# A change to a kernel

A Trainium2 kernel in Tile for eight cores. Each change is traced through the code before it is run; then its result is given, and at the end why.

## The inputs

The reference program's inputs, by name, type and shape, before any split over the cores:

~~~text
x: bfloat16 [8, 512, 32, 32]
L0_conv_gn_w: bfloat16 [512]
L0_conv_gn_b: bfloat16 [512]
L0_conv_qkv_w: bfloat16 [1536, 512]
L0_conv_qkv_b: bfloat16 [1536]
L0_conv_proj_w: bfloat16 [512, 512]
L0_conv_proj_b: bfloat16 [512]
L1_conv_gn_w: bfloat16 [512]
L1_conv_gn_b: bfloat16 [512]
L1_conv_wq: bfloat16 [512, 512]
L1_conv_bq: bfloat16 [512]
L1_conv_wk: bfloat16 [512, 512]
L1_conv_bk: bfloat16 [512]
L1_conv_wv: bfloat16 [512, 512]
L1_conv_bv: bfloat16 [512]
L1_conv_wp: bfloat16 [512, 512]
L1_conv_bp: bfloat16 [512]
~~~

## The kernel

This version passes the check below. Parts that the changes do not touch are left out, as marked.

~~~python
import contextlib
import ml_dtypes
import numpy as np
from concourse import mybir
import concourse.bass as bass
from concourse.replica_groups import get_cc_xor_peer_info
from concourse.kernels.custom_comms.mesh import tile_mesh_allgather_device
F32 = mybir.dt.float32
BF16 = mybir.dt.bfloat16
I32 = mybir.dt.int32
I16 = mybir.dt.int16
ALU = mybir.AluOpType
ACTF = mybir.ActivationFunctionType
AX = mybir.AxisListType
EN = mybir.EngineType
G8 = [list(range(8))]
MAGIC = 12582912.0
EPS = 1e-5
R_LO, R_HI = 1e-30, 1e20
BLK = 256
NB = 4
BLOCKS = [256] * 4
SENDS = [(b, (c, c + 1)) for b in range(3) for c in (0, 2)] + [(3, (c,)) for c in range(4)]
UNITS = [(j, n0) for j in range(4) for n0 in range(0, 1024, 256)]
STEPS = [(u, s2) for u in UNITS for s2 in range(4)]
def input_shard_spec():
    c8 = ("core_a", "core_b", "hbm")
    return {
        "x": (c8, None, None, None),
        "L1_conv_wk": (None, c8),
        "L1_conv_wp": (c8, None),
    }
class Consts:
    pass
def setup_consts(tc, pool):
    nc = tc.nc
    K = Consts()
    idn = np.eye(128, dtype=np.float32)
    grp = np.kron(np.eye(8, dtype=np.float32), np.ones((16, 16), dtype=np.float32)) / 16.0
    K.tab = pool.tile([128, 256], F32, name="ctab")
# ... lines 41 to 44 left out
    K.idb = pool.tile([128, 128], BF16, name="idb")
# ... lines 46 to 51 left out
    K.tab2 = pool.tile([128, 134], F32, name="ctab2")
# ... lines 53 to 56 left out
    K.onesb = pool.tile([128, 128], BF16, name="onesb")
    K.onesf = pool.tile([128, 128], F32, name="onesf")
    K.e0 = pool.tile([128, 128], BF16, name="e0")
    K.grph = pool.tile([128, 128], F32, name="grph")
    nc.gpsimd.tensor_scalar(K.grph[:], K.grp, 0.5, None, op0=ALU.mult)
    return K
def fill_consts(tc, K):
    nc = tc.nc
    nc.gpsimd.dma_start(out=K.tab2[:], in_=K.tab2_src[:, :])
    nc.gpsimd.memset(K.onesb[:], 1.0)
    nc.gpsimd.memset(K.onesf[:], 1.0)
    nc.gpsimd.memset(K.e0[:], 0.0)
    nc.gpsimd.memset(K.e0[0:1, :], 1.0)
def gather_stats(tc, sp, st, n, tag):
    allst = sp.tile([128, 8, 2 * n], F32, name=f"allst{tag}")
    tile_mesh_allgather_device(tc, allst[:], st[:], "R p f -> S p R f", replica_groups=G8)
    return allst
def quant_params(tc, K, sp, ps, allst, n, tag):
    nc = tc.nc
    w = 2 * n
    red = sp.tile([128, w], F32, name=f"red{tag}")
    nc.vector.tensor_reduce(red[:], allst[:].rearrange("p r f -> p f r"), axis=AX.X, op=ALU.max)
    pt = ps.tile([128, 512], F32, name="pt", tag="ps")
    nc.tensor.transpose(pt[0:w, 0:128], red[:], K.idf)
    gm = sp.tile([w, 1], F32, name=f"gm{tag}")
    nc.vector.tensor_reduce(gm[:], pt[0:w, 0:128], axis=AX.X, op=ALU.max)
    yield
    pb = ps.tile([128, 512], F32, name="pb", tag="ps")
# ... lines 85 to 89 left out
    scale = sp.tile([128, n], F32, name=f"scale{tag}")
    inv = sp.tile([128, n], F32, name=f"inv{tag}")
    hi = sp.tile([128, n], F32, name=f"hi{tag}")
# ... lines 93 to 95 left out
    zr = sp.tile([128, n], F32, name=f"zr{tag}")
    lo = sp.tile([128, n], F32, name=f"lo{tag}")
# ... lines 98 to 102 left out
def group_affine_fast(tc, K, sp, pg, stats, avg, w, b, tag):
    nc = tc.nc
    for i, st in enumerate(stats):
        if i == len(stats) - 1:
            yield
        if isinstance(st, tuple):
            sl, mat, st = st
        else:
            sl, mat = slice(0, 8), avg
        nc.tensor.matmul(pg[:, sl], lhsT=mat, rhs=st, start=i == 0, stop=i == len(stats) - 1, skip_group_check=True)
    yield
    pgv = pg[:, 0:8].rearrange("p (t s) -> p t s", s=2)
    mean = sp.tile([128, 4], F32, name=f"mean{tag}")
    m2 = sp.tile([128, 4], F32, name=f"m2{tag}")
    var = sp.tile([128, 4], F32, name=f"var{tag}")
    mw = sp.tile([128, 4], F32, name=f"mw{tag}")
    rstd = sp.tile([128, 4], F32, name=f"rstd{tag}")
    sc = sp.tile([128, 4], F32, name=f"gsc{tag}")
    bi = sp.tile([128, 4], F32, name=f"gbi{tag}")
    nc.scalar.activation(m2[:], pgv[:, :, 0], ACTF.Square)
    nc.vector.tensor_copy(mean[:], pgv[:, :, 0])
    nc.vector.scalar_tensor_tensor(var[:], pgv[:, :, 1], EPS, m2[:], op0=ALU.add, op1=ALU.subtract)
    nc.vector.tensor_tensor(mw[:], mean[:], w, op=ALU.mult)
    nc.scalar.activation(var[:], var[:], ACTF.Ln)
    nc.scalar.activation(rstd[:], var[:], ACTF.Exp, scale=-0.5)
    nc.vector.tensor_tensor(bi[:], rstd[:], mw[:], op=ALU.mult)
    nc.vector.tensor_tensor(sc[:], rstd[:], w, op=ALU.mult)
    nc.vector.tensor_tensor(bi[:], b, bi[:], op=ALU.subtract)
    yield sc, bi
def global_minmax(tc, K, sp, ps, st, n, tag):
    nc = tc.nc
    w = 2 * n
    allst = sp.tile([128, 8, w], F32, name=f"allst{tag}")
    tile_mesh_allgather_device(tc, allst[:], st[:], "R p f -> S p R f", replica_groups=G8)
    red = sp.tile([128, w], F32, name=f"red{tag}")
    nc.vector.tensor_reduce(red[:], allst[:].rearrange("p r f -> p f r"), axis=AX.X, op=ALU.max)
    pt = ps.tile([128, 512], F32, name="pt", tag="ps")
    nc.tensor.transpose(pt[0:w, 0:128], red[:], K.idf)
    gm = sp.tile([w, 1], F32, name=f"gm{tag}")
    nc.vector.tensor_reduce(gm[:], pt[0:w, 0:128], axis=AX.X, op=ALU.max)
    dg = sp.tile([w, w], F32, name=f"dg{tag}")
    nc.vector.tensor_scalar(dg[:], K.idf[0:w, 0:w], gm[:, 0:1], 0.0, op0=ALU.mult, op1=ALU.max)
    pb = ps.tile([128, 512], F32, name="pb", tag="ps")
    nc.tensor.matmul(pb[:, 0:w], lhsT=K.onesf[0:w, :], rhs=dg[:], start=True, stop=True)
    mm = sp.tile([128, w], F32, name=f"mm{tag}")
    nc.vector.tensor_copy(mm[:], pb[:, 0:w])
    scale = sp.tile([128, n], F32, name=f"scale{tag}")
    inv = sp.tile([128, n], F32, name=f"inv{tag}")
    hi = sp.tile([128, n], F32, name=f"hi{tag}")
# ... lines 152 to 154 left out
    zr = sp.tile([128, n], F32, name=f"zr{tag}")
# ... lines 156 to 159 left out
def group_affine(tc, K, sp, ps, mv, w, b, tag):
    nc = tc.nc
    pg = ps.tile([128, 512], F32, name="pg", tag="ps")
    nc.tensor.matmul(pg[:, 0:8], lhsT=K.grp, rhs=mv[:].rearrange("p t s -> p (t s)"), start=True, stop=True)
    gs = sp.tile([128, 4, 2], F32, name=f"gs{tag}")
    nc.vector.tensor_copy(gs[:], pg[:, 0:8].rearrange("p (t s) -> p t s", s=2))
    var = sp.tile([128, 4], F32, name=f"var{tag}")
# ... lines 167 to 169 left out
    rstd = sp.tile([128, 4], F32, name=f"rstd{tag}")
    nc.scalar.activation(rstd[:], var[:], ACTF.Exp, scale=-0.5)
    sc = sp.tile([128, 4], F32, name=f"gsc{tag}")
    bi = sp.tile([128, 4], F32, name=f"gbi{tag}")
# ... lines 174 to 177 left out
def body_safe(tc, ins, outs, K):
    safe = True
    nc = tc.nc
    PX = "s" if safe else "f"
    out = outs[0]
    PSUM = bass.MemoryType.PSUM
    big = tc.tile_pool(name=PX + "persist", bufs=1)
    with big as pp, tc.tile_pool(name=PX + "psc", bufs=2, space=PSUM) as psc, tc.tile_pool(
        name=PX + "ps", bufs=4, space=PSUM
    ) as ps:
        x1 = [pp.tile([128, 1024], F32, name=f"x1_{t}") for t in range(4)]
        fold = pp.tile([128, 8, 8, 64], BF16, name="fold")
        cols = pp.tile([128, 44], F32, name="cols")
        sm = pp
        st2 = pp.tile([128, 4, 2, 2], F32, name="st2")
        rall = pp.tile([128, 64], F32, name="rall")
        with tc.tile_pool(name=PX + "p1", bufs=1) as p1:
            xt = [p1.tile([128, 1024], BF16, name=f"xt{t}") for t in range(4)]
# ... lines 196 to 198 left out
            wn = [p1.tile([128, 4, 512], BF16, name=f"wn{i}") for i in range(3)]
# ... lines 200 to 204 left out
            vec = p1.tile([40, 128], BF16, name="vec")
# ... lines 206 to 223 left out
            vbc = p1.tile([128, 512], BF16, name="vbc")
# ... lines 225 to 228 left out
            pwn = p1.tile([128, 4, 512], BF16, name="pwn")
            nc.sync.dma_start(out=pwn[:], in_=ins["L0_conv_proj_w"].rearrange("(t p) c -> p t c", p=128))
            w1q = p1.tile([128, 4, 512], BF16, name="w1q")
            nc.sync.dma_start(out=w1q[:], in_=ins["L1_conv_wq"].rearrange("(t p) c -> p t c", p=128))
            w1v = p1.tile([128, 4, 512], BF16, name="w1v")
            nc.sync.dma_start(out=w1v[:], in_=ins["L1_conv_wv"].rearrange("(t p) c -> p t c", p=128))
            w1k = p1.tile([128, 4, 64], BF16, name="w1k")
            nc.sync.dma_start(out=w1k[:], in_=ins["L1_conv_wk"].rearrange("(t p) c -> p t c", p=128))
            w1p = p1.tile([64, 512], BF16, name="w1p")
            nc.sync.dma_start(out=w1p[:], in_=ins["L1_conv_wp"][:, :])
            pv = ps.tile([128, 512], BF16, name="pv", tag="ps")
# ... lines 240 to 242 left out
            bvec = p1.tile([128, 8], BF16, name="bvec")
            nc.scalar.copy(bvec[:], pv[:, 28:36])
            mv = sm.tile([128, 4, 2], F32, name="mv")
            for t in range(4):
                bs = p1.tile([128, 2, 6], F32, name=f"bs{t}")
# ... lines 248 to 250 left out
            m2 = sm.tile([128, 4], F32, name="m2")
# ... lines 252 to 254 left out
            h = [p1.tile([128, 1024], BF16, name=f"h{t}") for t in range(4)]
# ... lines 256 to 262 left out
            wT = [p1.tile([128, 4, 512], BF16, name=f"wT{i}") for i in range(3)]
            pT = p1.tile([128, 4, 512], BF16, name="pT")
            def transpose_w(dst, src, k, eng):
                pw = ps.tile([128, 512], BF16, name="pw", tag="ps")
                for j in range(4):
                    nc.tensor.transpose(pw[:, j * 128 : (j + 1) * 128], src[:, j, k * 128 : (k + 1) * 128], K.idb[:])
                if eng == "act":
                    nc.scalar.copy(dst[:, k, :], pw[:])
                else:
                    nc.vector.tensor_copy(dst[:, k, :], pw[:])
# ... lines 273 to 275 left out
            raw = [[p1.tile([128, 1024], BF16, name=f"raw{i}_{j}") for j in range(4)] for i in range(2)]
            st = sm.tile([128, 4], F32, name="stqk")
            for i in range(2):
                mx = p1.tile([128, 1024], BF16, name=f"mx{i}")
                mn = p1.tile([128, 1024], BF16, name=f"mn{i}")
                cb = (cqb, ckb)[i]
                for j in range(4):
                    pq = psc.tile([128, 1024], F32, name="pq", tag="sc")
# ... lines 284 to 306 left out
            escale = sm.tile([128, 1], F32, name="escale")
# ... lines 308 to 312 left out
            vraw = p1.tile([128, 8, 512], BF16, name="vraw")
            vmx = p1.tile([128, 512], BF16, name="vmx")
            vmn = p1.tile([128, 512], BF16, name="vmn")
            for s in range(8):
                pvv = ps.tile([128, 512], F32, name="pvv", tag="ps")
# ... lines 318 to 326 left out
            stv = sm.tile([128, 2], F32, name="stv")
# ... lines 328 to 330 left out
            q = [p1.tile([128, 1024], BF16, name=f"q{j}") for j in range(4)]
            kp = [p1.tile([128, 1024], BF16, name=f"kp{hd}") for hd in range(8)]
# ... lines 333 to 335 left out
            with tc.tile_pool(name=PX + "y", bufs=2) as yp:
                for j in range(4):
                    for i in (1, 0):
                        y = yp.tile([128, 1024], F32, name="y", tag="y")
# ... lines 340 to 346 left out
                va = p1.tile([128, 8, 8, 65], BF16, name="va")
                nc.gpsimd.memset(va[:, :, :, 64:65], 1.0)
                for s2 in range(4):
                    y = yp.tile([128, 1024], F32, name="y", tag="y")
# ... lines 351 to 363 left out
                w1pT = p1.tile([128, 4, 64], BF16, name="w1pT")
                pp_ = ps.tile([128, 512], BF16, name="pp_", tag="ps")
# ... lines 366 to 368 left out
                fmine = p1.tile([128, 8, 64], BF16, name="fmine")
                fbm = p1.tile([1, 2, 64], BF16, name="fbm")
                pf = ps.tile([128, 512], F32, name="pf", tag="ps")
                for kind in range(2):
                    L, R = ((w1q, w1k), (w1v, w1pT))[kind]
# ... lines 374 to 383 left out
                pf2 = ps.tile([128, 512], F32, name="pf2", tag="ps")
                for kind in range(2):
                    R = (w1k, w1pT)[kind]
# ... lines 387 to 398 left out
                fbp = p1.tile([128, 2, 64], BF16, name="fbp")
                fbg = p1.tile([128, 2, 8, 64], BF16, name="fbg")
# ... lines 401 to 405 left out
                pc = ps.tile([128, 512], F32, name="pc", tag="ps")
# ... lines 407 to 415 left out
                fcol = pp.tile([128, 8], F32, name="fcol")
                nc.vector.tensor_copy(fcol[:], pc[:, 0:8])
                nc.vector.tensor_tensor(fcol[:, 4:8], fcol[:, 4:8], cbp, op=ALU.add)
            with tc.tile_pool(name=PX + "att", bufs=2) as ap:
                PT = {}
                av = {}
                def scores_fast(u, s):
                    j, n = divmod(u, 2)
                    if s == 0:
                        PT[u] = ap.tile([128, 8, 2, 512], BF16, name="PT", tag="PT")
                    pq = psc.tile([128, 2, 512], F32, name="pq", tag="sc")
# ... lines 427 to 435 left out
                def scores_safe(u, c):
                    j, n = divmod(u, 2)
                    if c == 0:
                        PT[u] = ap.tile([128, 8, 2, 512], BF16, name="PT", tag="PT")
                    h2, tt = divmod(c, 4)
                    t = n * 4 + tt
                    pq = psc.tile([128, 1024], F32, name="pq", tag="sc")
# ... lines 443 to 451 left out
                def softmax_rows_T(pq, scale_ap, imm, dst):
                    rm = ap.tile([128, 1], F32, name="rm", tag="rm")
# ... lines 454 to 458 left out
                    pr = ap.tile([128, 1024], BF16, name="pr", tag="pr")
                    nc.scalar.activation(pr[:], pq[:], ACTF.Exp, bias=rm[:, 0:1], scale=scale_ap if imm is None else imm)
                    pt = ps.tile([128, 8, 128], BF16, name="ptr", tag="ps")
# ... lines 462 to 464 left out
                def av_chunk(u, c):
# ... lines 466 to 468 left out
                    if tt == 0:
                        av[u, h2] = ps.tile([128, 4, 65], F32, name="av", tag="ps")
# ... lines 471 to 480 left out
                def av_norm(u, h2):
                    if h2 == 0:
                        asb[u] = ap.tile([128, 4, 2, 64], BF16, name="asb", tag="asb")
                    a = av[u, h2]
                    rr = rall[:, (u * 2 + h2) * 4 : (u * 2 + h2) * 4 + 4]
                    nc.vector.reciprocal(rr, a[:, :, 64])
                    nc.vector.tensor_tensor(asb[u][:, :, h2, :], a[:, :, 0:64], rr.unsqueeze(2).broadcast_to([128, 4, 64]), op=ALU.mult)
                def proj_unit(u):
                    j, n = divmod(u, 2)
                    pt = ps.tile([128, 512], BF16, name="pta", tag="ps")
                    for tt in range(4):
                        nc.tensor.transpose(pt[:, tt * 128 : (tt + 1) * 128], asb[u][:, tt].rearrange("p h c -> p (h c)"), K.idb[:])
                    aT = ap.tile([128, 512], BF16, name="aT", tag="aT")
                    nc.vector.tensor_scalar(aT[:], pt[:], sv[:, 0:1], None, op0=ALU.mult)
                    for o in range(4):
                        pj = ps.tile([128, 512], F32, name="pj", tag="ps")
# ... lines 497 to 500 left out
                        else:
                            nc.vector.scalar_tensor_tensor(xs, pj[:], 1.0, xs, op0=ALU.mult, op1=ALU.add, accum_out=st2[:, o, n, 0:1])
                            junk = ap.tile([128, 512], BF16, name="junk", tag="junk")
# ... lines 504 to 519 left out
        mv1 = sm.tile([128, 4, 2], F32, name="mv1")
# ... lines 521 to 523 left out
        with tc.tile_pool(name=PX + "l1", bufs=1) as lp, tc.tile_pool(name=PX + "l1b", bufs=2) as lb:
            recv = [lp.tile([128, 8, 4, BLK], BF16, name=f"recv{b}") for b in range(NB)]
            h1 = [lp.tile([128, 1024], BF16, name=f"h1_{t}") for t in range(4)]
# ... lines 527 to 533 left out
            g = [lp.tile([128, 1024], BF16, name=f"g{t}") for t in range(4)]
            for i in range(4):
                pq = psc.tile([128, 1024], F32, name="pq", tag="sc")
# ... lines 537 to 549 left out
            vp = lp.tile([128, 8, 512], BF16, name="vp")
            for m in range(8):
                pvv = ps.tile([128, 512], F32, name="pvv", tag="ps")
# ... lines 553 to 567 left out
            fl = lp.tile([128, 2 * NB + 2], F32, name="fl")
            def l1_scores(b):
                P1[b] = lb.tile([128, 8, BLK], BF16, name="P1", tag="P1")
                n0 = b * BLK
                if not safe:
                    for mq in range(2):
                        pq = psc.tile([128, 4, BLK], F32, name="pq", tag="sc")
# ... lines 575 to 585 left out
                else:
                    for nt in range(BLK // 128):
                        nn = n0 + nt * 128
                        pq = psc.tile([128, 1024], F32, name="pq", tag="sc")
# ... lines 590 to 598 left out
                        rm = lb.tile([128, 1], F32, name="rm", tag="rm")
                        nc.vector.tensor_reduce(rm[:], pq[:], axis=AX.X, op=ALU.max)
                        nc.vector.tensor_scalar(rm[:], rm[:], -SC1, None, op0=ALU.mult)
                        pr = lb.tile([128, 1024], BF16, name="pr", tag="pr")
                        nc.scalar.activation(pr[:], pq[:], ACTF.Exp, bias=rm[:, 0:1], scale=SC1)
                        pt = ps.tile([128, 8, 128], BF16, name="ptr", tag="ps")
# ... lines 605 to 607 left out
                f4 = lb.tile([128, 4, BLK], BF16, name="f4", tag="f4")
# ... lines 609 to 611 left out
                rinv[b] = (lb.tile([128, BLK], F32, name="rinv", tag="rinv"), f4)
            def l1_out(b):
                n0 = b * BLK
                ri, f4 = rinv[b]
                pz = ps.tile([128, 512], F32, name="pz", tag="ps")
                nc.tensor.matmul(pz[:, 0:BLK], lhsT=K.onesb[:], rhs=f4[:, 0], start=True, stop=True)
                nc.vector.reciprocal(ri[:], pz[:, 0:BLK])
                ot = lb.tile([128, 4, BLK], BF16, name="ot", tag="ot")
                for cc2 in range(2):
                    po = ps.tile([128, 2, BLK], F32, name="po", tag="ps")
# ... lines 622 to 627 left out
                    tmp = lb.tile([128, 2, BLK], F32, name="tmp", tag="tmp")
# ... lines 629 to 644 left out
def body_fast(tc, ins, outs, K):
    nc = tc.nc
    out = outs[0]
    PSUM = bass.MemoryType.PSUM
    with tc.manual_schedule(engines={EN.PE, EN.Activation, EN.DVE}), tc.tile_pool(name="persist", bufs=1) as pp, tc.tile_pool(
        name="psc", bufs=2, space=PSUM
    ) as psc:
        x1 = [pp.tile([128, 1024], F32, name=f"x1_{t}") for t in range(4)]
        fold = pp.tile([128, 8, 8, 64], BF16, name="fold")
        colsG = pp.tile([128, 8], F32, name="colsG")
        colsA = pp.tile([128, 8], F32, name="colsA")
        colsB = pp.tile([128, 24], F32, name="colsB")
        fcol = pp.tile([128, 8], F32, name="fcol")
        st2 = pp.tile([128, 4, 4, 2], F32, name="st2")
        rall = pp.tile([128, 64], F32, name="rall")
# ... lines 660 to 663 left out
        warm = pp.tile([128, 512], BF16, name="warm")
        nc.vector.memset(warm[:], 0.0)
        def warm_pe(n):
            pw = psc.tile([128, 1024], F32, name="pwarm", tag="sc")
            for _ in range(n):
                nc.tensor.matmul(pw[:, 0:512], lhsT=warm[:, 0:128], rhs=warm[:], start=True, stop=True)
        with tc.tile_pool(name="p1", bufs=1) as p1, tc.tile_pool(name="ring", bufs=17) as rp, contextlib.ExitStack() as stack:
            raw = [[p1.tile([128, 1024], BF16, name=f"raw{i}_{j}") for j in range(4)] for i in range(2)]
            vraw = p1.tile([128, 8, 512], BF16, name="vraw")
            q = [p1.tile([128, 1024], BF16, name=f"q{j}") for j in range(4)]
            kp = [p1.tile([128, 1024], BF16, name=f"kp{hd}") for hd in range(4)]
            va = p1.tile([128, 8, 8, 65], BF16, name="va")
            pT = p1.tile([128, 4, 512], BF16, name="pT")
            fmine = p1.tile([128, 8, 64], BF16, name="fmine")
            fbp = p1.tile([128, 2, 64], BF16, name="fbp")
            fbg = p1.tile([128, 2, 8, 64], BF16, name="fbg")
            def quant1(y, src, inv, eng="dve"):
                if eng == "act":
                    nc.scalar.activation(y, src, ACTF.Copy, scale=inv)
                else:
                    nc.vector.tensor_scalar(y, src, inv, None, op0=ALU.mult)
            def quant2(dst, y, lo, hi):
                nc.vector.tensor_scalar(dst, y, hi, lo, op0=ALU.min, op1=ALU.max)
            p0 = stack.enter_context(tc.tile_pool(name="p0", bufs=1))
            ap = stack.enter_context(tc.tile_pool(name="att", bufs=2))
            with tc.tile_pool(name="ps", bufs=4, space=PSUM) as ps:
                xt = [p0.tile([128, 1024], BF16, name=f"xt{t}") for t in range(4)]
# ... lines 691 to 693 left out
                wn = [p0.tile([128, 4, 512], BF16, name=f"wn{i}") for i in range(3)]
                wv_ = ins["L0_conv_qkv_w"].rearrange("(j h t c) k -> t h c j k", h=2, t=3, c=64)
                vecG = p0.tile([8, 128], BF16, name="vecG")
                vecA = p0.tile([8, 128], BF16, name="vecA")
                vecB = p0.tile([24, 128], BF16, name="vecB")
                qb = ins["L0_conv_qkv_b"].rearrange("(j h t c) -> t j h c", h=2, t=3, c=64)
                def load_rows(dst, i, r):
                    d = dst[i * 4 : i * 4 + 4, :]
                    if len(r.shape) == 3:
                        d = d.rearrange("p (h c) -> p h c", h=2)
                    nc.gpsimd.dma_start(out=d, in_=r)
                def row4(name):
                    return ins[name].rearrange("(a b) -> a b", b=128)
# ... lines 707 to 714 left out
                vbc = p0.tile([128, 512], BF16, name="vbc")
# ... lines 716 to 723 left out
                w1q = p0.tile([128, 4, 512], BF16, name="w1q")
                nc.sync.dma_start(out=w1q[:], in_=ins["L1_conv_wq"].rearrange("(t p) c -> p t c", p=128))
                w1k = p0.tile([128, 4, 64], BF16, name="w1k")
                nc.sync.dma_start(out=w1k[:], in_=ins["L1_conv_wk"].rearrange("(t p) c -> p t c", p=128))
                w1p = p0.tile([64, 512], BF16, name="w1p")
                nc.sync.dma_start(out=w1p[:], in_=ins["L1_conv_wp"][:, :])
                w1v = p0.tile([128, 4, 512], BF16, name="w1v")
                nc.sync.dma_start(out=w1v[:], in_=ins["L1_conv_wv"].rearrange("(t p) c -> p t c", p=128))
                pwn = p0.tile([128, 4, 512], BF16, name="pwn")
# ... lines 733 to 735 left out
                wT = [p0.tile([128, 4, 512], BF16, name=f"wT{i}") for i in range(3)]
                def transpose_w_pe(src, k):
                    pw = ps.tile([128, 512], BF16, name="pw", tag="ps")
                    for j in range(4):
                        nc.tensor.transpose(pw[:, j * 128 : (j + 1) * 128], src[:, j, k * 128 : (k + 1) * 128], K.idb[:])
                    return pw
                def transpose_w(dst, src, k):
                    pw = transpose_w_pe(src, k)
                    nc.scalar.copy(dst[:, k, :], pw[:])
                def transpose_vec(vec, n):
                    pv = ps.tile([128, 512], BF16, name="pv", tag="ps")
                    nc.tensor.transpose(pv[:, 0:n], vec[:], K.idb[0:n, 0:n])
                    return pv
                mv = pp.tile([128, 4, 2], F32, name="mv")
                junk = p0.tile([128, 1024], BF16, name="junk0")
                mvh = pp.tile([128, 2], F32, name="mvh")
                for t in (0, 2, 3):
                    bs = p0.tile([128, 2, 6], F32, name=f"bs{t}")
# ... lines 754 to 766 left out
                pg = ps.tile([128, 512], F32, name="pg", tag="ps")
# ... lines 768 to 793 left out
                h = [p0.tile([128, 1024], BF16, name=f"h{t}") for t in range(4)]
# ... lines 795 to 798 left out
                stp = pp.tile([128, 4, 4], F32, name="stp")
                nc.vector.memset(stp[:, 1:4:2, 3:4], 0.0)
                def minmax_tree(mx, mn, w, cx, cn):
                    while w > 256:
                        w //= 2
                        nc.vector.tensor_tensor(mx[:, 0:w], mx[:, 0:w], mx[:, w : 2 * w], op=ALU.max)
                        nc.vector.tensor_tensor(mn[:, 0:w], mn[:, 0:w], mn[:, w : 2 * w], op=ALU.min)
                    nc.vector.tensor_reduce(cx, mx[:, 0:w], axis=AX.X, op=ALU.max)
                    nc.vector.tensor_reduce(cn, mn[:, 0:w], axis=AX.X, op=ALU.min, negate=True)
                def project_qk(i, between):
                    mx = p0.tile([128, 1024], BF16, name="mx", tag="mx")
                    mn = p0.tile([128, 1024], BF16, name="mn", tag="mn")
                    cb = (cqb, ckb)[i]
                    for j in range(4):
                        r = raw[i][j]
                        if i == 0 and j == 3:
                            for n in range(2):
                                sl = slice(n * 512, n * 512 + 512)
                                ph = ps.tile([128, 512], F32, name="ph", tag="ps")
# ... lines 818 to 827 left out
                        pq = psc.tile([128, 1024], F32, name="pq", tag="sc")
# ... lines 829 to 845 left out
                vmx = p0.tile([128, 1024], BF16, name="vmx")
                vmn = p0.tile([128, 1024], BF16, name="vmn")
                vv = vraw[:].rearrange("p (a b) c -> p a (b c)", b=2)
                def q_transposes(j):
                    for k in ((0, 1), (2,), (3,), ())[j]:
                        transpose_w(wT[0], wn[0], k)
# ... lines 852 to 854 left out
                bvec = p0.tile([128, 8], BF16, name="bvec")
# ... lines 856 to 858 left out
                def v_transposes(j):
                    transpose_w(wT[2], wn[2], j)
                    if j == 2:
                        transpose_w(wT[2], wn[2], 3)
                project_qk(0, v_transposes)
                stqk = pp.tile([128, 4], F32, name="stqk")
                nc.vector.tensor_reduce(stqk[:], stp[:], axis=AX.X, op=ALU.max)
                allqk = gather_stats(tc, pp, stqk, 2, "qk")
                w1pT = p0.tile([128, 4, 64], BF16, name="w1pT")
                def v_mm(s, ks):
                    pq, sl = vps[s]
                    for k in ks:
                        nc.tensor.matmul(pq[:, sl], lhsT=h[k][:, s * 128 : (s + 1) * 128], rhs=wT[2][:, k, :], start=k == 0, stop=False)
                def v_bias(s):
                    pq, sl = vps[s]
                    nc.tensor.matmul(pq[:, sl], lhsT=K.e0[:], rhs=vbc[:], start=False, stop=True)
                vps = {}
                def v_alloc(s2):
                    pq = psc.tile([128, 1024], F32, name="pq", tag="sc")
                    for b in range(2):
                        vps[2 * s2 + b] = (pq, slice(b * 512, b * 512 + 512))
                    return pq
# ... lines 881 to 885 left out
                pp_ = ps.tile([128, 512], BF16, name="pp_", tag="ps")
# ... lines 887 to 900 left out
                def quant_ops(j):
                    def y(i):
                        ya[i, j] = p1.tile([128, 1024], I16, name=f"y{i}", tag=f"y{i}")
                        quant1(ya[i, j][:], raw[i][j][:], iqk[:, i : i + 1])
                    def k2(c0=0, c1=1024):
                        quant2(kp[j][:, c0:c1], ya[1, j][:, c0:c1], lqk[:, 1:2], hqk[:, 1:2])
                    def q2(c0=0, c1=1024):
                        quant2(q[j][:, c0:c1], ya[0, j][:, c0:c1], lqk[:, 0:1], hqk[:, 0:1])
                    return y, k2, q2
# ... lines 910 to 915 left out
                escale = pp.tile([128, 1], F32, name="escale")
                nc.vector.scalar_tensor_tensor(escale[:], sqk[:, 0:1], 0.125, sqk[:, 1:2], op0=ALU.mult, op1=ALU.mult)
                PT = {}
                def scores(i):
                    (j, n0), s2 = STEPS[i]
                    pq = psc.tile([128, 2, 2, 256], F32, name="pq", tag="sc")
                    for b in range(2):
                        s = 2 * s2 + b
                        for h2 in range(2):
                            hs = slice(h2 * 64, h2 * 64 + 64)
                            nc.tensor.matmul(
                                pq[:, h2, b, :],
                                lhsT=kp[j][hs, s * 128 : (s + 1) * 128],
                                rhs=q[j][hs, n0 : n0 + 256],
                                start=True,
                                stop=True,
                            )
                    PT[i] = rp.tile([128, 2, 2, 256], BF16, name="PT", tag="PT")
                    nc.scalar.activation(PT[i][:], pq[:], ACTF.Exp, scale=ereg)
# ... lines 935 to 942 left out
                vmx2 = p0.tile([128, 512], BF16, name="vmx2")
                vmn2 = p0.tile([128, 512], BF16, name="vmn2")
# ... lines 945 to 949 left out
                for b in range(2):
                    ph = ps.tile([128, 512], F32, name="ph", tag="ps")
# ... lines 952 to 963 left out
                stv = pp.tile([128, 2], F32, name="stv")
                minmax_tree(vmx, vmn, 512, stv[:, 0:1], stv[:, 1:2])
                allv = gather_stats(tc, pp, stv, 1, "v")
            with tc.tile_pool(name="pav", bufs=2, space=PSUM) as pav, tc.tile_pool(name="pm", bufs=2, space=PSUM) as pm:
# ... lines 968 to 970 left out
                def av_step(i):
                    (j, n0), s2 = STEPS[i]
                    u = i // 4
                    if s2 == 0:
                        av[u] = pav.tile([128, 512], F32, name="av", tag="av")[:, 0:260].rearrange("p (m c) -> p m c", c=65)
                    for b in range(2):
                        for h2 in range(2):
                            for tt in range(2):
                                nc.tensor.matmul(
# ... lines 980 to 982 left out
                                    start=s2 == 0 and b == 0 and tt == 0 and h2 == 0,
                                    stop=s2 == 3 and b == 1,
                                    skip_group_check=True,
                                )
                    if s2 == 3:
                        asb[u] = ap.tile([128, 4, 64], BF16, name="asb", tag="asb")
# ... lines 989 to 993 left out
                def proj_t(u):
                    pt = pm.tile([128, 512], BF16, name="pta", tag="pm")
                    for tt in range(2):
                        nc.tensor.transpose(
                            pt[:, tt * 128 : (tt + 1) * 128], asb[u][:, 2 * tt : 2 * tt + 2].rearrange("p h c -> p (h c)"), K.idb[:]
                        )
                    aT[u] = ap.tile([128, 256], BF16, name="aT", tag="aT", bufs=3)
                    if u == 15:
                        nc.scalar.activation(aT[u][:], pt[:, 0:256], ACTF.Copy, scale=sv[:, 0:1])
                    else:
                        nc.vector.tensor_scalar(aT[u][:], pt[:, 0:256], sv[:, 0:1], None, op0=ALU.mult)
                def proj_o(u, o):
                    j, n0 = UNITS[u]
                    pj = pm.tile([128, 512], F32, name="pj", tag="pm")
                    nc.tensor.matmul(pj[:, 0:256], lhsT=pT[:, j, o * 128 : (o + 1) * 128], rhs=aT[u][:], start=True, stop=True)
                    xs = x1[o][:, n0 : n0 + 256]
                    if j < 3:
                        nc.vector.tensor_tensor(xs, pj[:, 0:256], xs, op=ALU.add)
                    else:
                        nc.vector.scalar_tensor_tensor(xs, pj[:, 0:256], 1.0, xs, op0=ALU.mult, op1=ALU.add, accum_out=st2[:, u - 12, o, 0:1])
                def squares(u, o, eng):
                    j, n0 = UNITS[u]
                    jk = ap.tile([128, 256], BF16, name="junk", tag=f"junk{eng}")
                    xs = x1[o][:, n0 : n0 + 256]
                    if eng == "act":
                        nc.scalar.activation(jk[:], xs, ACTF.Square, accum_out=st2[:, u - 12, o, 1:2])
                    else:
                        nc.vector.scalar_tensor_tensor(jk[:], xs, 1.0, xs, op0=ALU.mult, op1=ALU.mult, accum_out=st2[:, u - 12, o, 1:2])
                def v_quant():
                    yv = {}
                    def first(s2):
                        yv[s2] = ap.tile([128, 1024], I16, name="yv", tag="yv")
                        quant1(yv[s2][:], vv[:, s2], iv[:, 0:1])
                    def second(s2):
                        quant2(
                            va[:, 2 * s2 : 2 * s2 + 2, :, 0:64].rearrange("p a h c -> p (a h) c"),
                            yv[s2][:].rearrange("p (g c) -> p g c", c=64),
                            lv[:, 0:1],
                            hv[:, 0:1],
                        )
                    return first, second
                pfs = {}
                def fold_part(kind, c):
                    L, R = ((w1q, w1k), (w1v, w1pT))[kind]
                    if c == 0 and kind == 0:
                        pfs[0] = pm.tile([128, 512], F32, name="pf", tag="pm")
                    pf = pfs[0]
                    for d in range(4):
                        nc.tensor.matmul(
                            pf[:, (kind * 4 + c) * 64 : (kind * 4 + c + 1) * 64],
                            lhsT=L[:, d, c * 128 : (c + 1) * 128],
                            rhs=R[:, d, :],
                            start=d == 0,
                            stop=d == 3,
                        )
                def fold_bias():
                    pf2 = pm.tile([128, 512], F32, name="pf2", tag="pm")
                    for kind in range(2):
                        R = (w1k, w1pT)[kind]
                        for d in range(4):
                            nc.tensor.matmul(
                                pf2[0:1, kind * 64 : kind * 64 + 64],
                                lhsT=bvec[:, kind * 4 + d : kind * 4 + d + 1],
                                rhs=R[:, d, :],
                                start=d == 0,
                                stop=d == 3,
                            )
                    return pf2
                def fold_send(pf2):
                    nc.vector.tensor_copy(fmine[:].rearrange("p a b -> p (a b)"), pfs[0][:])
                    nc.vector.tensor_copy(fbp[0:1].rearrange("p a b -> p (a b)"), pf2[0:1, 0:128])
                    tile_mesh_allgather_device(tc, fold[:], fmine[:], "R p k f -> S p k R f", replica_groups=G8)
                    tile_mesh_allgather_device(tc, fbg[:], fbp[:], "R p k f -> S p k R f", replica_groups=G8)
                def fold_cols():
                    pc = pm.tile([128, 512], F32, name="pc", tag="pm")
# ... lines 1069 to 1079 left out
                class TagPool:
                    def tile(self, *a, **k):
                        k["tag"] = "av"
                        return pav.tile(*a, **k)
                def proj_w_transpose(k):
                    pw = pm.tile([128, 512], BF16, name="pw", tag="pm")
                    for j in range(4):
                        nc.tensor.transpose(pw[:, j * 128 : (j + 1) * 128], pwn[:, j, k * 128 : (k + 1) * 128], K.idb[:])
                    return lambda: nc.vector.tensor_copy(pT[:, k, :], pw[:])
                qv = quant_params(tc, K, pp, TagPool(), allv, 1, "v")
                N = len(STEPS)
                LAG = 16
                QV0 = 5
                AV0 = 7
                nav = 0
                pend = []
                sq = []
                turn = []
                def one_av(i):
                    nonlocal nav
                    av_step(nav)
                    nav += 1
                    if nav % 4 == 0:
                        turn.append((i + (1 if nav > 4 else 3), nav // 4 - 1))
                def piece_t(i):
                    _, u = turn.pop(0)
                    proj_t(u)
                    pend.extend((i + 2, u, k) for k in range(4))
                def piece_o(i):
                    _, u, o = pend.pop(0)
                    proj_o(u, o)
                    if u >= 12:
                        sq.append((i + 2, u, o))
                def burst(i, room):
                    go = True
                    while go:
                        go = False
                        if room > 0.13 and (turn and turn[0][0] <= i or pend and pend[0][0] <= i):
                            if turn and turn[0][0] <= i:
                                piece_t(i)
                            else:
                                piece_o(i)
                            room -= 0.131
                            go = True
                        if room > 0.26 and nav < min(N, i - 1, i - AV0 if i < AV0 + 4 else N):
                            one_av(i)
                            room -= 0.267
                            go = True
                for i in range(N):
                    while nav <= i - LAG:
                        one_av(i)
                    if i > 2:
                        scores(i)
                    if i == 3:
                        for c in range(8):
                            fold_part(c // 4, c % 4)
                    if i == 4:
                        fold_send(fold_bias())
                    if i == QV0:
                        next(qv)
                    if i == QV0 + 1:
                        sv, iv = next(qv)
                        pcopies = [proj_w_transpose(0)]
                        vq1, vq2 = v_quant()
                        vq1(0)
# ... lines 1145 to 1149 left out
                    if i == QV0 + 2:
                        pcopies.append(proj_w_transpose(1))
                        pcopies[0]()
                    if i in (17, 19):
                        proj_w_transpose((i - 13) // 2)()
                    for j, i0 in ((1, 11), (2, 24), (3, 40)):
# ... lines 1156 to 1160 left out
                    if 7 <= i <= 8:
                        dummy = pav.tile([128, 512], F32, name="dummy", tag="av")
                        nc.tensor.matmul(dummy[:], lhsT=warm[:, 0:128], rhs=warm[:], start=True, stop=True)
                    if i % 2 == 1:
                        burst(i, 0.65 if i in (17, 19) else 0.95 if i < N - 12 else 1.2)
                        if i == 13:
                            pcopies[1]()
                    if sq and sq[0][0] <= i < N - 1 and sq[0][1] == 12:
                        squares(*sq.pop(0)[1:], "dve")
                        if sq and sq[0][0] <= i and sq[0][1] == 12:
                            squares(*sq.pop(0)[1:], "dve")
                one_av(N)
                if pend:
                    piece_o(N)
                one_av(N)
                for k in range(2):
                    if pend:
                        piece_o(N)
                early = [p[1:] for p in sq]
                for u, o in early[:6]:
                    squares(u, o, "act")
                for p in list(turn):
                    piece_t(N)
                rest = [p[1:] for p in pend]
                pg = pav.tile([128, 512], F32, name="pg", tag="av")
                ga = group_affine_fast(
                    tc, K, pp, pg, [st2[:, u].rearrange("p t s -> p (t s)") for u in range(4)], K.grp2, gw1, gb1, "1"
                )
                squares(14, 1, "dve")
                for u, o in rest:
                    proj_o(u, o)
                    warm_pe(1)
                for u, o in early[6:] + rest:
                    if (u, o) != (14, 1):
                        squares(u, o, "dve" if u == 15 and o > 1 else "act")
# ... lines 1196 to 1201 left out
        with tc.tile_pool(name="l1", bufs=1) as lp, tc.tile_pool(name="l1b", bufs=2) as lb, tc.tile_pool(
            name="ps1", bufs=4, space=PSUM
        ) as ps:
            NB = len(BLOCKS)
            starts = [sum(BLOCKS[:b]) for b in range(NB)]
            recv = [lp.tile([128, 8, len(cts), BLOCKS[b]], BF16, name=f"recv{i}") for i, (b, cts) in enumerate(SENDS)]
            h1 = [lp.tile([128, 1024], BF16, name=f"h1_{t}") for t in range(4)]
            for n in range(2):
                sl = slice(n * 512, n * 512 + 512)
                for t in range(4):
                    if t == 3 or (n == 1 and t == 2):
                        nc.scalar.activation(h1[t][:, sl], x1[t][:, sl], ACTF.Identity, bias=gbi1[:, t : t + 1], scale=gsc1[:, t : t + 1])
                    else:
# ... lines 1215 to 1217 left out
            g = [lp.tile([128, 1024], BF16, name=f"g{t}") for t in range(4)]
            for i0 in (0, 2):
                pgq = {i: psc.tile([128, 1024], F32, name="pq", tag="sc") for i in (i0, i0 + 1)}
# ... lines 1221 to 1235 left out
            vp = lp.tile([128, 8, 512], BF16, name="vp")
            def l1_v(m):
                pvv = ps.tile([128, 512], F32, name="pvv", tag="ps")
# ... lines 1239 to 1253 left out
            fl = lp.tile([128, 2 * NB], F32, name="fl")
            MB = max(BLOCKS)
            def l1_scores(b, sums=True):
                w = BLOCKS[b]
                n0 = starts[b]
                P1[b] = lb.tile([128, 8, MB], BF16, name="P1", tag="P1")
                per = min(1024 // w, 8)
                for mq in range(8 // per):
                    pq = psc.tile([128, 1024], F32, name="pq", tag="sc")
# ... lines 1263 to 1273 left out
                    nc.scalar.activation(P1[b][:, mq * per : mq * per + per, 0:w], pqv, ACTF.Exp, scale=SC1)
                if not sums:
                    return
                f4 = lb.tile([128, 4, MB], BF16, name="f4", tag="f4")
                F4[b] = f4
# ... lines 1279 to 1281 left out
            def l1_norm(b):
                w = BLOCKS[b]
                pz = ps.tile([128, 512], F32, name="pz", tag="ps")
                nc.tensor.matmul(pz[:, 0:w], lhsT=K.onesb[:], rhs=F4[b][:, 0, 0:w], start=True, stop=True)
                ri = lb.tile([128, MB], F32, name="rinv", tag="rinv")
                nc.scalar.activation(ri[:, 0:w], pz[:, 0:w], ACTF.Ln)
                nc.scalar.activation(ri[:, 0:w], ri[:, 0:w], ACTF.Exp, scale=-1.0)
                RI[b] = ri
            RI = {}
            PO = {}
            def l1_mm(b, cc2):
                w = BLOCKS[b]
                po = PO[b, cc2] = ps.tile([128, 2, 256], F32, name="po", tag="ps")
                for c, ct in enumerate(cc2):
                    for m in range(8):
                        nc.tensor.matmul(
                            po[:, c, 0:w], lhsT=vp[:, m, ct * 128 : (ct + 1) * 128], rhs=P1[b][:, m, 0:w], start=m == 0, stop=m == 7
                        )
            def l1_evac(b, cc2):
                w = BLOCKS[b]
                n0 = starts[b]
                nn = len(cc2)
                po = PO[b, cc2]
                ri = RI[b]
                ot = lb.tile([128, nn, w], BF16, name="ot", tag=f"ot{nn}", bufs=3)
                tmp = lb.tile([128, 2, MB], F32, name="tmp", tag="tmp")
                nc.vector.tensor_tensor(tmp[:, 0:nn, 0:w], po[:, 0:nn, 0:w], ri[:, 0:w].unsqueeze(1).broadcast_to([128, nn, w]), op=ALU.mult)
                for c, ct in enumerate(cc2):
                    nc.vector.tensor_tensor(ot[:, c, :], tmp[:, c, 0:w], x1[ct][:, n0 : n0 + w], op=ALU.add)
                return ot
            orr = out.rearrange("b c h w -> b c (h w)").rearrange("b (t p) n -> p b t n", p=128)
            gall = lp.tile([128, 8, 1], F32, name="gall")
            with tc.collective(replica_groups=G8, shared_outs=[r[:] for r in recv] + [gall[:]], sems=len(SENDS) + 1) as cc:
# ... lines 1315 to 1341 left out
                def out_part(i):
                    b, cts = SENDS[i]
                    l1_mm(b, cts)
                    if b not in RI:
                        l1_norm(b)
                    send(i, l1_evac(b, cts))
                def window(b):
                    w = BLOCKS[b]
                    nc.vector.tensor_reduce(fl[:, 2 * b : 2 * b + 1], RI[b][:, 0:w], axis=AX.X, op=ALU.max)
                    nc.vector.tensor_reduce(fl[:, 2 * b + 1 : 2 * b + 2], RI[b][:, 0:w], axis=AX.X, op=ALU.min)
# ... lines 1352 to 1370 left out
                mm_ = lp.tile([128, 4], F32, name="mm_")
# ... lines 1372 to 1374 left out
                good = lp.tile([128, 1], F32, name="good")
                nc.vector.scalar_tensor_tensor(good[:], mm_[:, 1:2], R_LO, mm_[:, 0:1], op0=ALU.is_ge, op1=ALU.mult)
                P = P1[3]
                w = BLOCKS[3]
                f2 = lb.tile([128, 2, MB], BF16, name="f2", tag="f4")
                nc.vector.tensor_tensor(f2[:], P[:, 0:2], P[:, 2:4], op=ALU.add)
                nc.vector.tensor_tensor(f2[:, 0], f2[:, 0], f2[:, 1], op=ALU.add)
                def last_mm(ct, ms):
                    for m in ms:
                        nc.tensor.matmul(
                            PO[3, (ct,)][:, 0, 0:w],
                            lhsT=vp[:, m, ct * 128 : (ct + 1) * 128],
                            rhs=P[:, m, 0:w],
                            start=m == 0,
                            stop=m == 7,
                        )
                for ct in range(4):
                    PO[3, (ct,)] = ps.tile([128, 2, 256], F32, name="po", tag="ps")
                    last_mm(ct, range(4))
                pz = psc.tile([128, 1024], F32, name="pz", tag="sc")
# ... lines 1395 to 1399 left out
                RI[3] = lb.tile([128, MB], F32, name="rinv", tag="rinv")
# ... lines 1401 to 1412 left out
            pfl = ps.tile([128, 512], F32, name="pfl", tag="ps")
            nc.tensor.matmul(pfl[0:1, 0:8], lhsT=K.onesf[:, 0:1], rhs=gall[:].rearrange("p r f -> p (r f)"), start=True, stop=True)
            fsum = lp.tile([1, 1], F32, name="fsum")
            nc.vector.tensor_reduce(fsum[:], pfl[0:1, 0:8], axis=AX.X, op=ALU.add)
            flag = pp.tile([1, 1], I32, name="flag")
# ... lines 1418 to 1420 left out
def kernel(tc, ins, outs):
    with tc.tile_pool(name="consts", bufs=1) as cp:
        K = setup_consts(tc, cp)
        bad = body_fast(tc, ins, outs, K)
        with tc.If(bad == 1, preferred_fallthrough_block=False):
            body_safe(tc, ins, outs, K)
~~~

## The check

Each version is built for the chip and then run in the instruction-level simulator with its race detector on. The run must end, and the outputs must be finite and agree with the reference within bounds. A version can fail by a data race, a semaphore race, a deadlock, NaN or inf, wrong values, a read of memory that it has not written, or a refusal by the build. The simulator fills memory that was never written with NaN and refuses most reads of bytes that still belong to an earlier tile. Tile gives a tile its slot at its first write; tiles of one tag take their slots in the order in which the code first writes them, while other ready work may be reordered; a deadlock over slots is found when the kernel is built.

## Change 1, to the kernel above

~~~diff
--- before.py
+++ after.py
@@ -1110,7 +1110,20 @@
                     proj_o(u, o)
                     if u >= 12:
                         sq.append((i + 2, u, o))
-                def burst(i, room):
+                SWITCH, STEP, EXP, TO_PE, TO_ACT = 0.11, 0.265, 0.905, 0.17, 0.2
+                plan = dict(pe=0.0, exps=(-0.6, 1.2), whole=True)
+                def spend(t):
+                    plan["pe"] += t + (0.0 if plan["whole"] else SWITCH)
+                    plan["whole"] = True
+                def plan_scores():
+                    e0, e1 = plan["exps"]
+                    plan["pe"] = max(plan["pe"], e0 + TO_PE) + (SWITCH if plan["whole"] else 0.0) + STEP
+                    plan["whole"] = False
+                    plan["exps"] = (e1, max(e1, plan["pe"] + TO_ACT) + EXP)
+                def burst(i, over):
+                    room = plan["exps"][1] - TO_ACT - STEP - SWITCH - plan["pe"] - (0.0 if plan["whole"] else SWITCH) + over
+                    if room < 0.27 and not plan["whole"]:
+                        return
                     go = True
                     while go:
                         go = False
@@ -1119,27 +1132,34 @@
                                 piece_t(i)
                             else:
                                 piece_o(i)
-                            room -= 0.131
+                            spend(0.135)
+                            room -= 0.135
                             go = True
                         if room > 0.26 and nav < min(N, i - 1, i - AV0 if i < AV0 + 4 else N):
                             one_av(i)
-                            room -= 0.267
+                            spend(0.27)
+                            room -= 0.27
                             go = True
                 for i in range(N):
                     while nav <= i - LAG:
                         one_av(i)
                     if i > 2:
                         scores(i)
+                    plan_scores()
                     if i == 3:
                         for c in range(8):
                             fold_part(c // 4, c % 4)
+                        spend(1.07)
                     if i == 4:
                         fold_send(fold_bias())
+                        spend(0.27)
                     if i == QV0:
                         next(qv)
+                        spend(0.9)
                     if i == QV0 + 1:
                         sv, iv = next(qv)
                         pcopies = [proj_w_transpose(0)]
+                        spend(0.7)
                         vq1, vq2 = v_quant()
                         vq1(0)
                         lv, hv = next(qv)
@@ -1150,8 +1170,10 @@
                     if i == QV0 + 2:
                         pcopies.append(proj_w_transpose(1))
                         pcopies[0]()
+                        spend(0.27)
                     if i in (17, 19):
                         proj_w_transpose((i - 13) // 2)()
+                        spend(0.27)
                     for j, i0 in ((1, 11), (2, 24), (3, 40)):
                         if i0 <= i < i0 + 5:
                             y, k2, q2 = quant_ops(j)
@@ -1161,38 +1183,40 @@
                     if 7 <= i <= 8:
                         dummy = pav.tile([128, 512], F32, name="dummy", tag="av")
                         nc.tensor.matmul(dummy[:], lhsT=warm[:, 0:128], rhs=warm[:], start=True, stop=True)
-                    if i % 2 == 1:
-                        burst(i, 0.65 if i in (17, 19) else 0.95 if i < N - 12 else 1.2)
-                        if i == 13:
-                            pcopies[1]()
+                        spend(0.27)
+                    if i >= 9:
+                        burst(i, 0.05 if i < N - 8 else 0.25)
+                    if i == 13:
+                        pcopies[1]()
                     if sq and sq[0][0] <= i < N - 1 and sq[0][1] == 12:
                         squares(*sq.pop(0)[1:], "dve")
                         if sq and sq[0][0] <= i and sq[0][1] == 12:
                             squares(*sq.pop(0)[1:], "dve")
-                one_av(N)
-                if pend:
-                    piece_o(N)
-                one_av(N)
+                while nav < N:
+                    one_av(N)
+                    if pend:
+                        piece_o(N)
                 for k in range(2):
                     if pend:
                         piece_o(N)
                 early = [p[1:] for p in sq]
                 for u, o in early[:6]:
                     squares(u, o, "act")
-                for p in list(turn):
+                late = early[6:]
+                while turn:
                     piece_t(N)
                 rest = [p[1:] for p in pend]
                 pg = pav.tile([128, 512], F32, name="pg", tag="av")
                 ga = group_affine_fast(
                     tc, K, pp, pg, [st2[:, u].rearrange("p t s -> p (t s)") for u in range(4)], K.grp2, gw1, gb1, "1"
                 )
-                squares(14, 1, "dve")
+                for u, o in late[:1]:
+                    squares(u, o, "dve")
                 for u, o in rest:
                     proj_o(u, o)
                     warm_pe(1)
-                for u, o in early[6:] + rest:
-                    if (u, o) != (14, 1):
-                        squares(u, o, "dve" if u == 15 and o > 1 else "act")
+                for u, o in late[1:] + rest:
+                    squares(u, o, "dve" if u == 15 and o > 1 else "act")
                 warm_pe(2)
                 next(ga)
                 warm_pe(1)
~~~

### Trace

1. Hunks in order.
   - `burst(i, room)` becomes `burst(i, over)`. A Python-only clock is added (`plan`, `spend`, `plan_scores`); it touches no memory.
   - The burst body charges `spend` and uses 0.135 and 0.27 as costs.
   - The main loop calls `plan_scores()` and `spend(...)`. `burst` runs at every `i >= 9`; `pcopies[1]()` stays at i == 13.
   - The tail has `while nav < N`, `late = early[6:]`, `while turn`, and `late[:1]` in place of the fixed `squares(14, 1, ...)`.
   - Affected by the new order: tags `PT` (17), `av` (2), `pm` (2), `asb` (2), `aT` (3), the junk tags, and `st2`.

2. New names. `plan` is a mutated dict, so no `nonlocal` is needed. `SWITCH`, `STEP`, `EXP`, `TO_PE` and `TO_ACT` are floats and collide with nothing printed. No instruction with a new operand kind appears. The question is whether the new order holds a slot too long.

3. Clock, first trips. After i=0, pe=0.375 and exps=(1.2, 2.105). At i=3 pe is 3.445, then 4.625 after the 1.07 spend. After i=8 and its dummy, pe=9.73. At i=9 pe=10.105 and exps[1]=11.36, so room = 11.36-0.575-10.105-0.11+0.05 = 0.62. Steps 0 and 1 run, the limit being `i - AV0` = 2.

4. At i=10 room is about 0.50 and the limit is 3, so step 2 runs and nav=3. Is `va` for s2=2 quantised by then? The `v_quant` calls after `vq1(0)` are partly left out. The unchanged guard `i - AV0 if i < AV0 + 4` holds step k to i >= k+8, and even trips obey it too. Nothing printed contradicts it.

5. At i=11 room 0.63 gives steps 3 and 4. At nav=4, `turn` gets (14, 0). At i=12 one step runs; at i=13 two, so nav=8 and `turn` gets (14, 1). Does a `pm` tile collide with the `pw` held from i=7 to i=13 by `pcopies[1]`? The earliest `piece_t` is at 14, after the copy at 13. Hence that `pw` is freed first.

6. Middle trips:
   - i=14: `piece_t(0)`, one AV. i=15: `piece_t(1)`, one AV.
   - i=16: two `piece_o`, one AV. i=17: one `piece_o` only, since the transpose spend leaves 0.20.
   - i=18: one `piece_o`, and nav=12. i=19: `piece_t(2)`.
   - From i=20 each trip fits one piece and one AV. Room climbs by 0.015 to 0.545, where a second piece fits (0.14 > 0.13), then falls to 0.47. Double trips are 22, 28, 34, 40, 46, 52.

7. `asb` has two slots: unit u+2 is safe with `proj_t(u)` earlier in the manual order; too late, PE and DVE could wait for ever. `asb[2]` is written at i=18, after `piece_t(0)` at 14. Later a unit finishes every fourth trip (nav=16 at i=23, 20 at 27, ..., 48 at 55) and its `piece_t` runs in the next trip, because `turn` precedes `pend`. This closes through i=55.

8. `aT` has three slots, so it is enough that unit u-3 has no piece left when `piece_t(u)` runs. `pend` before `piece_t` is 3 at i=24, 4 at 28, 4 at 32, 4 at 36, 5 at 40, 5 at 44, 5 at 48, 6 at 52 and 6 at 56. Six means two pieces of u-2 and four of u-1: live tiles u-2, u-1 and u. Exactly three fit.

9. `PT` ring: nav=18 at i=25, a lag of seven that persists, so `while nav <= i - LAG` never fires. At i=9 only ten tiles are live and seventeen fit. `nav < min(N, i - 1, ...)` keeps each read to a step already scored.

10. Last trips use `over` 0.25. Does `piece_t(13)` get in before the tail, which runs no `piece_t` until all AVs are issued?
    - i=56: room 0.715; `piece_t(11)`, AV to nav=49, two `piece_o`; pend 8.
    - From 57 the clock is PE-bound and room is 0.67: piece, AV, piece. A third piece sits at 0.13 against 0.13, so rounding decides.
    - Without the third: i=57, 58, 59 give nav 50, 51, 52 and pend 6, 4, 2; `turn` gets (60, 12). i=60: `piece_t(12)`, nav=53, one piece. i=61: the last unit-11 piece, then unit 12 is not due until 62, so two AVs fit (0.265 > 0.26), nav=55. i=62: nav=56, `turn` gets (63, 13). i=63: `piece_t(13)`.
    - With the third, `pend` empties sooner and AVs come no later; nav reaches 56 by i=62 on each branch. In the tail `asb` holds only units 14 and 15.

11. Tail. From about nav=57 the loop alternates `one_av` with `piece_o` and finishes unit 15; the old two fixed calls would not have matched this count. `pend` (about five pieces of units 12 and 13) drains, so `while turn` adds `aT` for 14 and 15 only. `pg` takes an `av` slot after all `av` tiles have been read by their normalisation, which sits under `s2 == 3` in `av_step` (partly left out).

12. Is every `st2` cell written before the `pg` matmuls? Each `proj_o` of units 12 to 15 writes sum column 0. Squares cover `early[:6]`, `late[:1]`, and `late[1:] + rest`, which together are all remaining entries once. `rest` is units 14 and 15, never below 12, so `u - 12` stays in range. `next(ga)` comes after all of them.

13. `pT` columns: k=1 is copied at 13, while unit 4 projects after i=28; k=2 and 3 are copied at 17 and 19, well before units 8 and 12. Every `pm` tile from i=14 on in the printed lines has its evacuation issued directly after its matmuls.

14. Weighing: all changes are order only, and Tile supplies the waits. The riskiest accesses are `asb[15]` in the tail and the fully used `aT` ring at i=52 and 56. The first is closed by `turn[0][0] <= i` at i=63, because nav reaches 56 by i=62; the second by the count of six. The forecast is a pass, with a slot deadlock as the residual risk.

Verdict before the run: it passes the check (chance of passing: 87 in 100).

### Result

The version passed the check.

## Why change 1 passed

A near version read memory that it had not written, or went out of bounds:

~~~text
concourse.bass_interp.WorkerFailure: Worker process crashed during simulation: 1 (exit code 1), 2 (exit code 1), 3 (exit code 1), 4 (exit code 1), 5 (exit code 1), 6 (exit code 1), 7 (exit code 1), 8 (exit code 1)
Worker 1 raised RuntimeError: Attempt to read data for sbuf tensor st2_124 (id: 22) accessed memory that's partially uninitialized
(The other workers' errors are in this exception's `raised`, and on stderr.)
~~~

From that version to this one:

~~~diff
--- before.py
+++ after.py
@@ -1186,5 +1186,5 @@
                         spend(0.27)
                     if i >= 9:
-                        burst(i, 0.0 if i < N - 8 else 0.25)
+                        burst(i, 0.05 if i < N - 8 else 0.25)
                     if i == 13:
                         pcopies[1]()
@@ -1193,8 +1193,8 @@
                         if sq and sq[0][0] <= i and sq[0][1] == 12:
                             squares(*sq.pop(0)[1:], "dve")
-                one_av(N)
-                if pend:
-                    piece_o(N)
-                one_av(N)
+                while nav < N:
+                    one_av(N)
+                    if pend:
+                        piece_o(N)
                 for k in range(2):
                     if pend:
@@ -1203,5 +1203,6 @@
                 for u, o in early[:6]:
                     squares(u, o, "act")
-                for p in list(turn):
+                late = early[6:]
+                while turn:
                     piece_t(N)
                 rest = [p[1:] for p in pend]
@@ -1210,11 +1211,11 @@
                     tc, K, pp, pg, [st2[:, u].rearrange("p t s -> p (t s)") for u in range(4)], K.grp2, gw1, gb1, "1"
                 )
-                squares(14, 1, "dve")
+                for u, o in late[:1]:
+                    squares(u, o, "dve")
                 for u, o in rest:
                     proj_o(u, o)
                     warm_pe(1)
-                for u, o in early[6:] + rest:
-                    if (u, o) != (14, 1):
-                        squares(u, o, "dve" if u == 15 and o > 1 else "act")
+                for u, o in late[1:] + rest:
+                    squares(u, o, "dve" if u == 15 and o > 1 else "act")
                 warm_pe(2)
                 next(ga)
~~~

The place most likely to break is the hand-over from the loop to the tail. `group_affine_fast` multiplies all of `st2[:, u]`, u = 0 to 3, and units 14 and 15 write `st2` only after their AV steps have all been issued. `one_av` appends a unit to `turn` only when `nav % 4 == 0`, so unit 15 needs nav = 64.

The guard `nav < min(N, i - 1, ...)` lets nav reach 62 at most in the loop. With the new cadence it ends near 57. `while nav < N:` issues the remaining steps whatever the count, and every unit gets its `piece_t` and `proj_o`.

The near version had two fixed `one_av(N)` calls there. With nav = 62 they would have completed unit 15, and all of `st2` would have been written. The message, `st2_124 ... partially uninitialized`, therefore implies nav below 58: units 14 and 15 never entered `turn`, so `st2[:, 2]` held only what the fixed `squares(14, 1, "dve")` wrote and `st2[:, 3]` stayed unwritten. The reader is likely the `pg` matmul, since the message names no instruction.

In the kernel before the change, the fixed bursts left nav at exactly 62, which the two calls completed. The deciding rule is from the code, with the checker's refusal of unwritten bytes.

On a chip. No chip run of this version is shown, and a pass in the simulator leaves that open.

The trace in hindsight. The forecast was right. Step 11 decided it: "The old two fixed calls would not have matched this count" (57 + 2 = 59), and step 12 completes the coverage of `st2`.

The clock recounts correctly: 0.375, 4.625, 9.73, room 0.62, and `pend` 3 to 6.

Step 4 is false in "holds step k to i >= k+8": the guard applies only for i < 11, and by step 5 step 4 runs at i = 11. Step 9 is false in "a lag of seven that persists": on step 10's branch nav = 55 at i = 61, a lag of six. Step 14 is false in "all changes are order only": `squares(14, 1, "dve")` is gone, and (14, 1), which step 12 puts in `rest`, is now squared with "act". All three are harmless.

Steps 4 and 11 lean on left-out lines, the `v_quant` calls and `av_step`. The pass settles these for the simulator only; the slot doubt is settled by the build.

To carry over. When a software-pipelined loop is repaced, check that its drain runs until the step counter reaches the total, and that every statistics column read afterwards is written whatever count the loop ends on.
